# A change to a kernel

A Trainium2 kernel in Tile for eight cores. Each change is traced through the code before it is run; then its result is given, and at the end why.

## The inputs

From the reference program:

~~~python
kernel_name = 'mk_seq_postln_d1_jaxref_r4_c9b5e2'
~~~

The reference program's inputs, by name, type and shape, before any split over the cores:

~~~text
L0_attn_x: bfloat16 [8, 2048, 256]
L0_attn_Wq: bfloat16 [256, 256]
L0_attn_bq: bfloat16 [256]
L0_attn_Wk: bfloat16 [256, 256]
L0_attn_bk: bfloat16 [256]
L0_attn_Wv: bfloat16 [256, 256]
L0_attn_bv: bfloat16 [256]
L0_attn_Wo: bfloat16 [256, 256]
L0_attn_bo: bfloat16 [256]
L0_attn_rw: bfloat16 [16, 16, 64]
L0_ffn_Wg: bfloat16 [256, 1024]
L0_ffn_bg: bfloat16 [1024]
L0_ffn_Wu: bfloat16 [256, 1024]
L0_ffn_bu: bfloat16 [1024]
L0_ffn_Wd: bfloat16 [1024, 256]
L0_ffn_bd: bfloat16 [256]
L0_ffn_Wq: bfloat16 [256, 512]
L0_ffn_keys: bfloat16 [4, 64, 2, 64]
L0_ffn_down_embed: bfloat16 [1024, 256]
L0_ffn_up_embed: bfloat16 [1024, 256]
~~~

## The kernel

This version passes the check below.

~~~python
import concourse.bass as bass
import concourse.tile as tile
from concourse import mybir
from concourse.masks import make_identity
F32 = mybir.dt.float32
BF16 = mybir.dt.bfloat16
I32 = mybir.dt.int32
ALU = mybir.AluOpType
ACTF = mybir.ActivationFunctionType
AX = mybir.AxisListType
def input_shard_spec():
    return {"L0_attn_x": (("core_a", "core_b", "hbm"), None, None)}
def kernel(tc: tile.TileContext, ins: dict, outs: list) -> None:
    nc = tc.nc
    out = outs[0][:]
    x_in = ins["L0_attn_x"][:]
    A = lambda n: ins["L0_attn_" + n][:]
    Fi = lambda n: ins["L0_ffn_" + n][:]
    V, S, P, T = nc.vector, nc.scalar, nc.gpsimd, nc.tensor
    EPS = 1e-6
    LNEPS = 1e-5
    from contextlib import ExitStack
    with ExitStack() as st:
        pool = lambda name, bufs: st.enter_context(tc.sbuf_pool(name=name, bufs=bufs))
        psum = lambda name, bufs: st.enter_context(tc.psum_pool(name=name, bufs=bufs))
        cp = pool("const", 1)
        px = pool("px", 3)
        p2 = pool("p2", 2)
        pa_st = ExitStack()
        pa = pa_st.enter_context(tc.sbuf_pool(name="pa", bufs=1))
        pa3 = pa_st.enter_context(tc.sbuf_pool(name="pa3", bufs=3))
        ps_mm = psum("ps_mm", 4)
        ps_y = psum("ps_y", 1)
        ps_sm = psum("ps_sm", 2)
        ps_g = psum("ps_g", 1)
        MM = lambda: ps_mm.tile([128, 512], F32, name="mm", tag="mm")
        SM = lambda shape, dt, name: ps_sm.tile(shape, dt, name=name, tag="sm")
        Y2 = lambda: ps_y.tile([128, 512], F32, name="yy2", tag="yy2")
        warm = cp.tile([128, 1], F32, name="warm")
        P.memset(warm[:], 0.0)
        warm2 = cp.tile([128, 1], F32, name="warm2")
        S.activation(out=warm2[:], in_=warm[:], func=ACTF.Silu)
        wz = cp.tile([128, 128], BF16, name="wz")
        V.memset(wz[:], 0.0)
        wp_ = ps_y.tile([128, 512], F32, name="yy2", tag="yy2")
        for _ in range(22):
            T.matmul(wp_[:, 0:128], wz[:], wz[:], start=True, stop=True)
        x_sb = pa.tile([128, 16, 256], BF16, name="x_sb")
        xv = x_in[0].rearrange("(p t) d -> p t d", t=16)
        wk = cp.tile([128, 2, 256], BF16, name="wk")
        wv = cp.tile([128, 2, 256], BF16, name="wv")
        wq = cp.tile([128, 2, 256], BF16, name="wq")
        wo = cp.tile([128, 2, 256], BF16, name="wo")
        rwl = pa.tile([128, 2, 64], BF16, name="rwl")
        brow = cp.tile([128, 2, 256], BF16, name="brow")
        bcol_in = pa.tile([32, 128], BF16, name="bcol_in")
        bk_in = pa.tile([2, 128], BF16, name="bk_in")
        wg = cp.tile([128, 2, 1024], BF16, name="wg")
        wu = cp.tile([128, 2, 1024], BF16, name="wu")
        de = cp.tile([128, 8, 256], BF16, name="de")
        ue = cp.tile([128, 8, 256], BF16, name="ue")
        wd = cp.tile([128, 8, 256], BF16, name="wd")
        wfq = pa.tile([128, 2, 4, 2, 64], BF16, name="wfq")
        keys = pa.tile([128, 2, 128], BF16, name="keys")
        ident = cp.tile([128, 128], BF16, name="ident")
        make_identity(nc, ident[:])
        bvb = pa.tile([128, 256], BF16, name="bvb")
        cen = cp.tile([128, 2, 256], BF16, name="cen")
        P.memset(cen[:], -1.0 / 256)
        for dc in range(2):
            V.tensor_tensor(out=cen[:, dc, dc * 128:dc * 128 + 128], in0=cen[:, dc, dc * 128:dc * 128 + 128],
                            in1=ident[:], op=ALU.add)
        V.memset(brow[:], 0.0)
        w2 = lambda a: a.rearrange("(c p) e -> p c e", p=128)
        vec = lambda a: a.rearrange("(c p) -> c p", p=128)
        ld = nc.sync.dma_start
        ld2 = nc.scalar.dma_start
        ld(out=x_sb[:, 0:4, :], in_=xv[:, 0:4, :])
        ld2(out=wk[:], in_=w2(A("Wk")))
        ld(out=bk_in[:], in_=vec(A("bk")))
        ld2(out=bcol_in[16:18, :], in_=vec(A("bq")))
        ld(out=x_sb[:, 4:8, :], in_=xv[:, 4:8, :])
        ld2(out=rwl[:], in_=A("rw").rearrange("(c h) e f -> (h e) c f", c=2))
        ld(out=wv[:], in_=w2(A("Wv")))
        ld2(out=bcol_in[0:8, :], in_=vec(Fi("bg")))
        ld2(out=bcol_in[8:16, :], in_=vec(Fi("bu")))
        ld(out=x_sb[:, 8:12, :], in_=xv[:, 8:12, :])
        ld(out=wq[:], in_=w2(A("Wq")))
        ld(out=x_sb[:, 12:16, :], in_=xv[:, 12:16, :])
        ld(out=bvb[:], in_=A("bv").partition_broadcast(128))
        ld(out=wo[:], in_=w2(A("Wo")))
        ld(out=brow[0:1, 0, :], in_=A("bo").unsqueeze(0))
        ld(out=brow[0:1, 1, :], in_=Fi("bd").unsqueeze(0))
        ld(out=keys[:], in_=w2(Fi("keys").rearrange("h k p n -> (h k) (p n)")))
        for dc in range(2):
            src = Fi("Wq")[dc * 128:(dc + 1) * 128, :].rearrange("d (p h n) -> d p h n", p=2, h=4)
            for pp in range(2):
                ld(out=wfq[:, dc, :, pp, :], in_=src[:, pp])
        ld(out=de[:], in_=w2(Fi("down_embed")))
        ld(out=wg[:], in_=w2(Fi("Wg")))
        ld(out=wu[:], in_=w2(Fi("Wu")))
        ld(out=wd[:], in_=w2(Fi("Wd")))
        ld(out=ue[:], in_=w2(Fi("up_embed")))
        hm_i = cp.tile([128, 8], I32, name="hm_i")
        P.iota(hm_i[:], [[-16, 8]], base=0, channel_multiplier=1)
        hm1 = cp.tile([128, 8], BF16, name="hm1")
        hm = cp.tile([128, 8], BF16, name="hm")
        V.tensor_scalar(out=hm1[:], in0=hm_i[:], scalar1=0.0, scalar2=None, op0=ALU.is_ge)
        V.scalar_tensor_tensor(out=hm[:], in0=hm_i[:], scalar=15.0, in1=hm1[:], op0=ALU.is_le, op1=ALU.mult)
        rwb = cp.tile([128, 2, 8, 64], BF16, name="rwb")
        rwf = rwb[:].rearrange("p c h f -> p c (h f)")
        ones0 = cp.tile([128, 128], BF16, name="ones0")
        P.memset(ones0[:], 0.0)
        P.memset(ones0[0:1, :], 1.0)
        epsc = cp.tile([128, 128], BF16, name="epsc")
        P.memset(epsc[:], EPS)
        kvm = cp.tile([128, 8, 34], BF16, name="kvm")
        P.memset(kvm[:], 0.0)
        P.memset(kvm[0:64, :, 0:16], 1.0)
        P.memset(kvm[0:64, :, 32:33], 1.0)
        P.memset(kvm[64:128, :, 16:32], 1.0)
        P.memset(kvm[64:128, :, 33:34], 1.0)
        kio = cp.tile([128, 512], I32, name="kio")
        P.iota(kio[:], [[0, 8], [1, 64]], base=0, channel_multiplier=0)
        iotaJ = cp.tile([128, 128, 2], BF16, name="iotaJ")
        P.iota(iotaJ[:], [[1, 128], [0, 2]], base=0, channel_multiplier=0, allow_small_or_imprecise_dtypes=True)
        mhalf = cp.tile([128, 4], F32, name="mhalf")
        P.memset(mhalf[:], -0.5)
        iota8 = cp.tile([128, 8, 32], BF16, name="iota8")
        P.iota(iota8[:], [[1, 8], [0, 32]], base=0, channel_multiplier=0, allow_small_or_imprecise_dtypes=True)
        tokm = cp.tile([128, 4, 32], BF16, name="tokm")
        P.memset(tokm[:], 0.0)
        for q in range(4):
            P.memset(tokm[32 * q:32 * q + 32, q, :], 1.0)
        BG = lambda c: bcol[:, c:c + 1]
        BU = lambda c: bcol[:, 8 + c:9 + c]
        BQ = lambda m: bcol[:, 16 + m:17 + m]
        BK = lambda m: bkcol[:, m:m + 1]
        fold = pa.tile([128, 8, 128], F32, name="fold")
        def centre(w, n):
            h = 128
            P.tensor_tensor(out=fold[:, 0:n, 0:h], in0=w[:, :, 0:h], in1=w[:, :, h:2 * h], op=ALU.add)
            while h > 1:
                h //= 2
                P.tensor_tensor(out=fold[:, 0:n, 0:h], in0=fold[:, 0:n, 0:h], in1=fold[:, 0:n, h:2 * h], op=ALU.add)
            P.tensor_scalar(out=fold[:, 0:n, 0:1], in0=fold[:, 0:n, 0:1], scalar1=-1.0 / 256, scalar2=None, op0=ALU.mult)
            P.tensor_tensor(out=w[:], in0=w[:], in1=fold[:, 0:n, 0:1].to_broadcast([128, n, 256]), op=ALU.add)
        centre(wo, 2)
        centre(brow, 2)
        centre(wd, 8)
        centre(ue, 8)
        xT = cp.tile([128, 2, 2048], BF16, name="xT")
        vext = pa.tile([128, 16, 8, 34], BF16, name="vext")
        P.memset(vext[:, :, :, 32:34], 1.0)
        bcol = cp.tile([128, 18], F32, name="bcol")
        bkcol = cp.tile([128, 2], F32, name="bkcol")
        kvm2 = cp.tile([128, 8, 34], BF16, name="kvm2")
        P.memset(kvm2[:, :, 32:34], 0.0)
        epsn = cp.tile([128, 8, 2], BF16, name="epsn")
        P.memset(epsn[:], 1.0 / 128)
        kvx = ps_g.tile([128, 8, 34], F32, name="kvx", tag="g")
        deT = cp.tile([128, 2, 1024], BF16, name="deT")
        keyT = cp.tile([128, 2, 128], BF16, name="keyT")
        wfqT = cp.tile([128, 4, 256], BF16, name="wfqT")
        wsim = cp.tile([128, 2, 512], BF16, name="wsim")
        kvb = cp.tile([128, 8, 34], BF16, name="kvb")
        dp = st.enter_context(tc.tile_pool(name="land", bufs=1, space=bass.MemoryType.DRAM))
        every = [dp.tile([8, 128, 1024], BF16, name="every0"), dp.tile([8, 128, 512], BF16, name="every1")]
        lastland = [cp.tile([128, 8, 256], BF16, name="ll%d" % t) for t in range(4)]
        ET = mybir.EngineType
        qTs, qps = {}, {}
        def q_chunks(b, PS=None, dve=()):
            bs = slice(b * 512, b * 512 + 512)
            def qT_piece(m):
                if m == 0:
                    qTs[b] = p2.tile([128, 2, 512], BF16, name="qT")
                    qps[b] = p2.tile([128, 8, 512], BF16, name="qp")
                pp = (PS or MM)()
                for dc in range(2):
                    T.matmul(pp[:], wq[:, dc, m * 128:m * 128 + 128], xT[:, dc, bs], start=dc == 0, stop=dc == 1)
                S.activation(out=qTs[b][:, m, :], in_=pp[:], func=ACTF.Identity, bias=BQ(m), scale=1.0)
            def qp_piece(pr):
                m, r = pr // 4, pr % 4
                pp = (PS or MM)()
                T.matmul(pp[:], rwf[:, m, r * 128:r * 128 + 128], qTs[b][:, m, :], start=True, stop=True)
                if pr in dve:
                    V.tensor_scalar(out=qps[b][:, pr, :], in0=pp[:], scalar1=0.0, scalar2=None, op0=ALU.max)
                else:
                    S.activation(out=qps[b][:, pr, :], in_=pp[:], func=ACTF.Relu)
            return [lambda m=m: qT_piece(m) for m in range(2)] + [lambda p=p: qp_piece(p) for p in range(8)]
        def x_transpose(b):
            bs = slice(b * 512, b * 512 + 512)
            tp = SM([128, 2, 512], BF16, "tp")
            for t in range(4):
                for dc in range(2):
                    T.transpose(tp[:, dc, t * 128:t * 128 + 128], x_sb[:, 4 * b + t, dc * 128:dc * 128 + 128], ident[:])
            if b == 0:
                for dc in range(2):
                    V.tensor_copy(out=xT[:, dc, bs], in_=tp[:, dc])
            else:
                S.copy(out=xT[:, :, bs], in_=tp[:])
        kTs = {}
        def k_proj(b, m):
            bs = slice(b * 512, b * 512 + 512)
            if m == 0:
                kTs[b] = pa.tile([128, 2, 512], BF16, name="kT%d" % (b % 2))
            pp = MM()
            for dc in range(2):
                T.matmul(pp[:], wk[:, dc, m * 128:m * 128 + 128], xT[:, dc, bs], start=dc == 0, stop=dc == 1)
            S.activation(out=kTs[b][:, m, :], in_=pp[:], func=ACTF.Identity, bias=BK(m), scale=1.0)
        def v_pair(tt0):
            vp = Y2()
            for u in range(2):
                for dc in range(2):
                    T.matmul(vp[:, u * 256:u * 256 + 256], xT[:, dc, (tt0 + u) * 128:(tt0 + u) * 128 + 128], wv[:, dc, :],
                             start=dc == 0, stop=dc == 1)
            S.activation(out=vext[:, tt0:tt0 + 2, :, 0:32].rearrange("p t a b -> p (t a) b"),
                         in_=vp[:].rearrange("p (a b) -> p a b", b=32), func=ACTF.Copy)
        kpts = {}
        def k_feat(tt):
            b, t = tt // 4, tt % 4
            kpts[tt] = pa3.tile([128, 2, 4, 128], BF16, name="kpt")
            for m in range(2):
                pp = MM()
                T.matmul(pp[:], kTs[b][:, m, t * 128:t * 128 + 128], rwf[:, m, :], start=True, stop=True)
                V.tensor_scalar(out=kpts[tt][:, m].rearrange("p r f -> p (r f)"), in0=pp[:], scalar1=0.0, scalar2=EPS,
                                op0=ALU.max, op1=ALU.add)
        def kv_acc(tt):
            for pr in range(8):
                T.matmul(kvx[:, pr, :], kpts[tt][:, pr // 4, pr % 4, :], vext[:, tt, pr, :],
                         start=(tt == 0 and pr == 0), stop=tt == 15, skip_group_check=True)
        def wsim_part(dc, pp):
            wp = MM()
            for h in range(4):
                T.matmul(wp[:, h * 64:h * 64 + 64], wfqT[pp * 64:pp * 64 + 64, h, dc * 128:dc * 128 + 128],
                         keyT[pp * 64:pp * 64 + 64, h // 2, (h % 2) * 64:(h % 2) * 64 + 64], start=True, stop=True)
            S.copy(out=wsim[:, dc, pp * 256:pp * 256 + 256], in_=wp[:, 0:256])
        def deT_part(dc, half):
            tp = ps_mm.tile([128, 4, 128], BF16, name="tp2", tag="mm")
            for c in range(4):
                T.transpose(tp[:, c, :], de[:, half * 4 + c, dc * 128:dc * 128 + 128], ident[:])
            S.copy(out=deT[:, dc, half * 512:half * 512 + 512], in_=tp[:].rearrange("p a b -> p (a b)"))
        with tc.manual_schedule(engines={ET.PE, ET.Activation, ET.DVE}):
            x_transpose(0)
            bct = SM([128, 32], BF16, "bct")
            T.transpose(bct[:, 0:2], bk_in[:], ident[0:2, 0:2])
            V.tensor_copy(out=bkcol[:], in_=bct[:, 0:2])
            k_proj(0, 0)
            k_proj(0, 1)
            for c in range(2):
                V.tensor_tensor(out=rwb[:, c], in0=rwl[:, c].unsqueeze(1).to_broadcast([128, 8, 64]),
                                in1=hm[:].unsqueeze(2).to_broadcast([128, 8, 64]), op=ALU.mult)
            q0 = q_chunks(0, lambda: SM([128, 512], F32, "qps"))
            for tt in range(16):
                b = tt // 4
                if tt % 2 == 0:
                    v_pair(tt)
                if b < 3:
                    if tt % 4 == 1:
                        x_transpose(b + 1)
                    elif tt % 4 == 2:
                        k_proj(b + 1, 0)
                    elif tt % 4 == 3:
                        k_proj(b + 1, 1)
                    elif tt == 4:
                        bct = SM([128, 32], BF16, "bct")
                        T.transpose(bct[:, 0:18], bcol_in[0:18, :], ident[0:18, 0:18])
                        V.tensor_copy(out=bcol[:], in_=bct[:, 0:18])
                        q0.pop(0)()
                    elif tt == 8:
                        q0.pop(0)()
                else:
                    q0.pop(0)()
                k_feat(tt)
                if b == 3:
                    q0.pop(0)()
                if tt >= 2:
                    kv_acc(tt - 2)
            V.tensor_tensor(out=kvm2[:, :, 0:32], in0=bvb[:].rearrange("p (a b) -> p a b", b=32), in1=kvm[:, :, 0:32],
                            op=ALU.mult)
            kv_acc(14)
            tp = SM([128, 2, 128], BF16, "tp3")
            for c in range(2):
                T.transpose(tp[:, c, :], keys[:, c, :], ident[:])
            S.copy(out=keyT[:], in_=tp[:])
            kv_acc(15)
            t1 = pa.tile([128, 8, 34], F32, name="t1")
            V.tensor_tensor(out=t1[:], in0=kvm2[:], in1=kvx[:, :, 32:33].to_broadcast([128, 8, 34]), op=ALU.mult)
            kvf = pa.tile([128, 8, 34], F32, name="kvf")
            V.tensor_tensor(out=kvf[:], in0=kvx[:], in1=kvm[:], op=ALU.mult)
            V.tensor_tensor(out=kvb[:], in0=kvf[:], in1=t1[:], op=ALU.add)
            tp = SM([128, 4, 256], BF16, "tp4")
            for h in range(4):
                for dc in range(2):
                    T.transpose(tp[:, h, dc * 128:dc * 128 + 128], wfq[:, dc, h].rearrange("d p n -> d (p n)"), ident[:])
            S.copy(out=wfqT[:], in_=tp[:])
        pa_st.close()
        p3 = st.enter_context(tc.sbuf_pool(name="p3", bufs=3, reuse_waits="tile"))
        p4 = st.enter_context(tc.sbuf_pool(name="p4", bufs=4, reuse_waits="tile"))
        p5 = st.enter_context(tc.sbuf_pool(name="p5", bufs=2, reuse_waits="tile"))
        def ln_stats(yp):
            sq = p3.tile([128, 256], BF16, name="sq")
            ss = p3.tile([128, 1], F32, name="ss")
            S.activation(out=sq[:], in_=yp, func=ACTF.Square, accum_out=ss[:])
            rs = p3.tile([128, 1], F32, name="rs")
            P.tensor_scalar(out=rs[:], in0=ss[:], scalar1=1.0 / 256, scalar2=LNEPS, op0=ALU.mult, op1=ALU.add)
            P.tensor_tensor(out=rs[:], in0=rs[:], in1=mhalf[:, 0:1], op=ALU.pow)
            return rs[:]
        def ln_pair(b, ts):
            B = blk[b]
            mv = p3.tile([128, 2, 2], F32, name="mvp")
            for i, t in enumerate(ts):
                bst = p3.tile([128, 6], F32, name="bst")
                V.bn_stats(out=bst[:], in_=B.yp[t])
                V.bn_aggr(out=mv[:, i, :], in_=bst[:])
            rs = p3.tile([128, 2], F32, name="rsp")
            P.tensor_scalar(out=rs[:], in0=mv[:, :, 1], scalar1=LNEPS, scalar2=None, op0=ALU.add)
            P.tensor_tensor(out=rs[:], in0=rs[:], in1=mhalf[:, 0:2], op=ALU.pow)
            for i, t in enumerate(ts):
                B.ln[t] = rs[:, i:i + 1]
        class Blk:
            pass
        blk = [Blk() for _ in range(4)]
        def A1p(b, t):
            B = blk[b]
            if t == 0:
                B.ob = p2.tile([128, 4, 256], BF16, name="obf")
                B.oT = p2.tile([128, 2, 512], BF16, name="oT")
                B.x1 = p2.tile([128, 4, 256], BF16, name="x1")
                B.x1T = px.tile([128, 2, 512], BF16, name="x1T")
                B.tv = p2.tile([128, 2, 16, 8], F32, name="tv")
                B.yp, B.ln, B.at, B.sp = {}, {}, {}, {}
            qp = qps[b]
            if b == 0 and t >= 2:
                at = ps_mm.tile([128, 8, 34], F32, name="atm", tag="mm")
            else:
                at = SM([128, 8, 34], F32, "at")
            T.matmul(at[:], epsc[:], kvb[:], start=True, stop=False, skip_group_check=True)
            T.matmul(at[:, :, 32:34], epsc[:], epsn[:], start=False, stop=False, skip_group_check=True)
            for pr in range(8):
                T.matmul(at[:, pr, :], qp[:, pr, t * 128:t * 128 + 128], kvb[:, pr, :], start=False, stop=pr == 7,
                         skip_group_check=True)
            B.at[t] = at
        def A1v(b, t):
            B = blk[b]
            at = B.at[t]
            rn = p3.tile([128, 8, 2], F32, name="rn")
            V.reciprocal(out=rn[:], in_=at[:, :, 32:34])
            V.tensor_tensor(out=B.ob[:, t, :].rearrange("p (a h d) -> p a h d", a=8, h=2),
                            in0=at[:, :, 0:32].rearrange("p a (h d) -> p a h d", h=2),
                            in1=rn[:].unsqueeze(3).to_broadcast([128, 8, 2, 16]), op=ALU.mult)
        def A2(b, t):
            B = blk[b]
            tp = SM([128, 2, 128], BF16, "tpo")
            for dc in range(2):
                T.transpose(tp[:, dc, :], B.ob[:, t, dc * 128:dc * 128 + 128], ident[:])
            S.copy(out=B.oT[:, :, t * 128:t * 128 + 128], in_=tp[:])
        def A3p(b, t):
            B = blk[b]
            gs = slice(b * 512 + t * 128, b * 512 + t * 128 + 128)
            GB = lambda: ps_g.tile([128, 512], F32, name="gb", tag="g")
            YS = lambda: SM([128, 512], F32, "ys")
            yp = (MM if b else (Y2, GB, YS, YS)[t])()[:, 0:256]
            T.matmul(yp, ones0[:], brow[:, 0, :], start=True, stop=False)
            for dc in range(2):
                T.matmul(yp, xT[:, dc, gs], cen[:, dc, :], start=False, stop=False)
            for dc in range(2):
                T.matmul(yp, B.oT[:, dc, t * 128:t * 128 + 128], wo[:, dc, :], start=False, stop=dc == 1)
            B.yp[t] = yp
        def A3v(b, t):
            blk[b].ln[t] = ln_stats(blk[b].yp[t])
        def A3b(b, t):
            B = blk[b]
            rs = B.ln[t]
            S.activation(out=B.x1[:, t, :], in_=B.yp[t], func=ACTF.Copy, scale=rs)
        def A4(b, t):
            B = blk[b]
            if b == 0:
                tp = ps_mm.tile([128, 2, 128], BF16, name="tpm", tag="mm")
            else:
                tp = SM([128, 2, 128], BF16, "tpo")
            for dc in range(2):
                T.transpose(tp[:, dc, :], B.x1[:, t, dc * 128:dc * 128 + 128], ident[:])
            S.copy(out=B.x1T[:, :, t * 128:t * 128 + 128], in_=tp[:])
        def A5p(b, t):
            B = blk[b]
            sp = SM([128, 512], F32, "sim")
            for dc in range(2):
                T.matmul(sp[:], B.x1T[:, dc, t * 128:t * 128 + 128], wsim[:, dc, :], start=dc == 0, stop=dc == 1)
            B.sp[t] = sp
        def A5v(b, t):
            B = blk[b]
            sp = B.sp[t]
            pk = p5.tile([128, 512], I32, name="pk")
            V.scalar_tensor_tensor(out=pk[:], in0=sp[:].bitcast(I32), scalar=-64, in1=kio[:],
                                   op0=ALU.bitwise_and, op1=ALU.bitwise_or)
            pkf = pk[:].bitcast(F32)
            for pp in range(2):
                for h in range(4):
                    V.max(out=B.tv[:, pp, t * 4 + h, :], in_=pkf[:, (pp * 4 + h) * 64:(pp * 4 + h) * 64 + 64])
        def A1(b, t):
            A1p(b, t)
            A1v(b, t)
        def A3(b, t):
            A3p(b, t)
            A3v(b, t)
        def A5(b, t):
            A5p(b, t)
            A5v(b, t)
        SEGS = [(0, 1, 8, 0), (1, 2, 4, 8), (2, 4, 2, 12), (4, 8, 1, 16)]
        def K1(b):
            B = blk[b]
            tv = B.tv
            ti = p2.tile([128, 2, 16, 8], I32, name="ti")
            V.tensor_scalar(out=ti[:], in0=tv[:].bitcast(I32), scalar1=63, scalar2=None, op0=ALU.bitwise_and)
            tx = p2.tile([128, 16, 8], I32, name="tx")
            V.tensor_scalar(out=tx[:], in0=ti[:, 0], scalar1=64, scalar2=1023, op0=ALU.mult, op1=ALU.min)
            B.cv = p2.tile([128, 16, 20], F32, name="cv")
            B.cj = p2.tile([128, 16, 20], I32, name="cj")
            for (a0, a1, nb, off) in SEGS:
                na = a1 - a0
                shp = [128, 16, na, nb]
                P.tensor_tensor(out=B.cv[:, :, off:off + na * nb].rearrange("p g (a b) -> p g a b", a=na),
                                in0=tv[:, 0, :, a0:a1].unsqueeze(3).to_broadcast(shp),
                                in1=tv[:, 1, :, 0:nb].unsqueeze(2).to_broadcast(shp), op=ALU.add)
                V.tensor_tensor(out=B.cj[:, :, off:off + na * nb].rearrange("p g (a b) -> p g a b", a=na),
                                in0=tx[:, :, a0:a1].unsqueeze(3).to_broadcast(shp),
                                in1=ti[:, 1, :, 0:nb].unsqueeze(2).to_broadcast(shp), op=ALU.bitwise_or)
        def K2(b):
            B = blk[b]
            cpk = p2.tile([128, 16, 20], I32, name="cpk")
            V.scalar_tensor_tensor(out=cpk[:], in0=B.cv[:].bitcast(I32), scalar=-1024, in1=B.cj[:],
                                   op0=ALU.bitwise_and, op1=ALU.bitwise_or)
            B.sel = p2.tile([128, 16, 8], F32, name="sel")
            for g in range(16):
                V.max(out=B.sel[:, g, :], in_=cpk[:, g, :].bitcast(F32))
            B.df = p2.tile([128, 16, 8], F32, name="df")
            V.tensor_tensor(out=B.df[:], in0=B.sel[:], in1=B.sel[:, :, 0:1].to_broadcast([128, 16, 8]), op=ALU.subtract)
        def K3(b):
            B = blk[b]
            si = B.sel[:].rearrange("p a b -> p (a b)").bitcast(I32)
            li = p2.tile([128, 128], I32, name="li")
            V.tensor_scalar(out=li[:], in0=si, scalar1=127, scalar2=None, op0=ALU.bitwise_and)
            hi = p2.tile([128, 128], I32, name="hi")
            V.tensor_scalar(out=hi[:], in0=si, scalar1=7, scalar2=7, op0=ALU.logical_shift_right, op1=ALU.bitwise_and)
            lb = p2.tile([128, 128], BF16, name="lb")
            P.tensor_copy(out=lb[:], in_=li[:])
            hb = p2.tile([128, 128], BF16, name="hb")
            P.tensor_copy(out=hb[:], in_=hi[:])
            B.lb, B.hb = lb, hb
        def K4(b):
            B = blk[b]
            lb, hb = B.lb, B.hb
            B.lT = p2.tile([128, 4, 32], BF16, name="lT")
            hT = p2.tile([128, 4, 32], BF16, name="hT")
            V.transpose(B.lT[:].rearrange("p a b -> p (a b)"), lb[:])
            V.transpose(hT[:].rearrange("p a b -> p (a b)"), hb[:])
            sm = p2.tile([128, 16], F32, name="smx")
            V.tensor_reduce(out=sm[:], in_=B.ex[:], axis=AX.X, op=ALU.add)
            rc = p2.tile([128, 16], F32, name="rc")
            V.reciprocal(out=rc[:], in_=sm[:])
            pb = p2.tile([128, 16, 8], BF16, name="pb")
            V.tensor_tensor(out=pb[:], in0=B.ex[:], in1=rc[:].unsqueeze(2).to_broadcast([128, 16, 8]), op=ALU.mult)
            pT = p2.tile([128, 4, 32], BF16, name="pT")
            V.transpose(pT[:].rearrange("p a b -> p (a b)"), pb[:].rearrange("p a b -> p (a b)"))
            B.X = p2.tile([128, 4, 8, 32], BF16, name="X")
            V.tensor_tensor(out=B.X[:], in0=hT[:].unsqueeze(2).to_broadcast([128, 4, 8, 32]),
                            in1=iota8[:].unsqueeze(1).to_broadcast([128, 4, 8, 32]), op=ALU.is_equal)
            B.pm = p2.tile([128, 4, 4, 32], BF16, name="pm")
            P.tensor_tensor(out=B.pm[:], in0=pT[:].unsqueeze(2).to_broadcast([128, 4, 4, 32]),
                            in1=tokm[:].unsqueeze(1).to_broadcast([128, 4, 4, 32]), op=ALU.mult)
            B.Y, B.XP = {}, {}
        def onehot(b, s):
            B = blk[b]
            t, hh = s // 2, s % 2
            Y = p4.tile([128, 8, 128, 2], BF16, name="Y")
            lv = B.lT[:, t, hh * 16:hh * 16 + 16].rearrange("p (a b) -> p a b", b=2).unsqueeze(2)
            V.tensor_tensor(out=Y[:], in0=lv.to_broadcast([128, 8, 128, 2]),
                            in1=iotaJ[:].unsqueeze(1).to_broadcast([128, 8, 128, 2]), op=ALU.is_equal)
            B.Y[s] = Y
        def xprod(b, s):
            B = blk[b]
            t, hh = s // 2, s % 2
            if hh == 0:
                B.XP[t] = p3.tile([128, 8, 4, 32], BF16, name="XP")
            cs = slice(4 * hh, 4 * hh + 4)
            (V if hh and (b < 3 or t < 1) else P).tensor_tensor(out=B.XP[t][:, cs], in0=B.X[:, t, cs].unsqueeze(2).to_broadcast([128, 4, 4, 32]),
                            in1=B.pm[:, t].unsqueeze(1).to_broadcast([128, 4, 4, 32]), op=ALU.mult)
        def guz_gu(b, c):
            B = blk[b]
            if c == 0:
                B.hid = p2.tile([128, 8, 512], BF16, name="hid")
                B.Sz = p2.tile([128, 8, 512], BF16, name="Sz")
                B.ot = p2.tile([128, 4, 256], BF16, name="ot")
                B.y2, B.ln2, B.Pt, B.G = {}, {}, {}, {}
            cs_ = slice(c * 128, c * 128 + 128)
            x1T = B.x1T
            gp = MM()
            for dc in range(2):
                T.matmul(gp[:], wg[:, dc, cs_], x1T[:, dc, :], start=dc == 0, stop=dc == 1)
            sg = p3.tile([128, 512], BF16, name="sg")
            S.activation(out=sg[:], in_=gp[:], func=ACTF.Silu, bias=BG(c), scale=1.0)
            up = MM()
            for dc in range(2):
                T.matmul(up[:], wu[:, dc, cs_], x1T[:, dc, :], start=dc == 0, stop=dc == 1)
            us = p3.tile([128, 512], BF16, name="us")
            S.activation(out=us[:], in_=up[:], func=ACTF.Identity, bias=BU(c), scale=1.0)
            P.tensor_tensor(out=B.hid[:, c, :], in0=us[:], in1=sg[:], op=ALU.mult)
        def guz_z(b, c):
            B = blk[b]
            zp = MM()
            for dc in range(2):
                T.matmul(zp[:], deT[:, dc, c * 128:c * 128 + 128], B.x1T[:, dc, :], start=dc == 0, stop=dc == 1)
            S.activation(out=B.Sz[:, c, :], in_=zp[:], func=ACTF.Silu)
        def Gp(b, s):
            B = blk[b]
            t, hh = s // 2, s % 2
            if hh == 0:
                B.Pt[t] = p2.tile([128, 8, 4, 2, 16], BF16, name="Pt")
            if b < 3 or s == 0:
                G = ps_g.tile([128, 8, 4, 16], F32, name="G", tag="g")
            else:
                G = ps_mm.tile([128, 8, 4, 16], F32, name="G", tag="mm")
            for i in range(16):
                T.matmul(G[:, :, :, i], B.Y[s][:, i // 2, :, i % 2], B.XP[t][:, :, :, hh * 16 + i], start=True, stop=True)
            B.G[s] = G
            if b >= 2:
                B.G[s] = p5.tile([128, 8, 4, 16], BF16, name="gs")
                S.copy(out=B.G[s][:], in_=G[:])
        def Gv(b, s):
            B = blk[b]
            t, hh = s // 2, s % 2
            Szv = B.Sz[:].rearrange("p c (t q h s) -> p c t q h s", t=4, q=4, h=2)
            V.tensor_tensor(out=B.Pt[t][:, :, :, hh, :], in0=B.G[s][:], in1=Szv[:, :, t, :, hh, :], op=ALU.mult)
        def y2_mlp(b, t):
            B = blk[b]
            ts = slice(t * 128, t * 128 + 128)
            YS = lambda: SM([128, 512], F32, "ys")
            yp = (YS if b == 3 and t % 2 == 0 else Y2)()[:, 0:256]
            T.matmul(yp, ones0[:], brow[:, 1, :], start=True, stop=False)
            for dc in range(2):
                T.matmul(yp[:, dc * 128:dc * 128 + 128], B.x1T[:, dc, ts], ident[:], start=False, stop=False)
            for c in range(8):
                T.matmul(yp, B.hid[:, c, ts], wd[:, c, :], start=False, stop=False)
            B.y2[t] = yp
        def y2_exp(b, t):
            B = blk[b]
            yp = B.y2[t]
            for c in range(8):
                T.matmul(yp, B.Pt[t][:, c].rearrange("p q h s -> p (q h s)"), ue[:, c, :], start=False, stop=c == 7)
        def y2_v(b, t):
            blk[b].ln2[t] = ln_stats(blk[b].y2[t])
        def ln2_apply(b, t):
            B = blk[b]
            rs = B.ln2[t]
            S.activation(out=B.ot[:, t, :], in_=B.y2[t], func=ACTF.Copy, scale=rs)
        grp = [list(range(8))]
        cch = []
        outr = out.rearrange("r (p t) d -> r p t d", t=16)
        outp = out.rearrange("r (p t) d -> p r t d", t=16)
        lands = []
        def send(cc, i, land, b, t0, t1):
            ot = blk[b].ot[:, t0:t1, :].rearrange("p t d -> p (t d)")
            T0, T1 = 4 * b + t0, 4 * b + t1
            in_dram = any(land is e for e in every)
            if in_dram:
                land = land[:]
            inc = cc.remote_dma_broadcast_einops(land, ot, remote_sem=cc.sems[i],
                                                 repeat="R p f -> S R p f" if in_dram else "R p f -> S p R f")
            cc.wait_inc(cc.sems[i], inc, acquire=[land])
            if in_dram:
                ld(out=outr[:, :, T0:T1, :].rearrange("r p t d -> r p (t d)"), in_=land)
            else:
                ld(out=outp[:, :, T0:T1, :].rearrange("p r t d -> p r (t d)"), in_=land)
        def send_first():
            with tc.collective(replica_groups=grp, shared_outs=[every[0][:]], sems=1) as cc:
                send(cc, 0, every[0], 0, 0, 4)
        def open_sends():
            lands.extend([cp.tile([128, 8, 512], BF16, name="xT"), p2.tile([128, 8, 512], BF16, name="qp"),
                          p2.tile([128, 2, 8, 256], BF16, name="qp")])
            cm = tc.collective(replica_groups=grp, shared_outs=[e[:] for e in every[1:] + lands + lastland], sems=9)
            cch.append((cm, cm.__enter__()))
        def send_tile(t):
            send(cch[0][1], 4 + t, lastland[t][:], 3, t, t + 1)
        def expk(b):
            B = blk[b]
            B.ex = p2.tile([128, 16, 8], F32, name="ex")
            S.activation(out=B.ex[:], in_=B.df[:], func=ACTF.Exp)
        with tc.manual_schedule(engines={ET.PE, ET.Activation, ET.DVE, ET.Pool}):
            q1 = q_chunks(1, dve=range(8))
            nq = lambda: q1.pop(0)()
            for t in range(4):
                A1p(0, t)
            A1v(0, 0)
            A1v(0, 1)
            A2(0, 0)
            A1v(0, 2)
            A2(0, 1)
            A3p(0, 0)
            A1v(0, 3)
            A2(0, 2)
            A3p(0, 1)
            A2(0, 3)
            nq()
            A3p(0, 2)
            A3p(0, 3)
            ln_pair(0, (0, 1))
            ln_pair(0, (2, 3))
            nq()
            for i in range(2):
                wsim_part(0, i)
            deT_part(0, 0)
            A3b(0, 0)
            A3b(0, 1)
            nq()
            for i in range(2):
                wsim_part(1, i)
            A4(0, 0)
            A4(0, 1)
            nq()
            A3b(0, 2)
            A3b(0, 3)
            nq()
            deT_part(1, 0)
            A4(0, 2)
            A4(0, 3)
            for p in range(-1, 3):
                qn = q_chunks(p + 3) if p + 3 < 4 else []
                a = p + 2 if p < 2 else None
                for k in range(8):
                    t, hh = k // 2, k % 2
                    inA = lambda i: a is not None and 0 <= i < 4
                    if p == 1 and k == 7:
                        open_sends()
                    if p >= 0:
                        Gp(p, k)
                    if k < 4:
                        A5p(p + 1, k)
                    if p < 0 and 1 <= k < 3:
                        deT_part(k - 1, 1)
                    if p < 0 and k == 0:
                        guz_gu(0, 0)
                        for _ in range(3):
                            nq()
                        guz_z(0, 0)
                        for _ in range(2):
                            nq()
                    if inA(k):
                        A1p(a, k)
                    if hh == 0:
                        if t > 0 and p >= 0:
                            y2_v(p, t - 1)
                        elif t == 0 and p > 0:
                            y2_v(p - 1, 3)
                    if inA(k - 3):
                        A3v(a, k - 3)
                    if inA(k - 4):
                        A4(a, k - 4)
                    if p >= 0 or k > 0:
                        guz_gu(p + 1, k)
                    if k == 5:
                        expk(p + 1)
                    if inA(k - 1):
                        A2(a, k - 1)
                    if inA(k - 3):
                        A3b(a, k - 3)
                    if p >= 0 and hh == 1:
                        y2_mlp(p, t)
                    if p >= 0 or k > 0:
                        guz_z(p + 1, k)
                    for _ in range(2 if k >= 6 else 1):
                        if qn:
                            qn.pop(0)()
                    if p >= 0 and k == 0:
                        Gv(p, k)
                    if inA(k):
                        A1v(a, k)
                    if p >= 0 and k > 0:
                        Gv(p, k)
                    if k < 4:
                        A5v(p + 1, k)
                    if inA(k - 2):
                        A3p(a, k - 2)
                    if p >= 0 and hh == 1:
                        y2_exp(p, t)
                    if k == 3:
                        K1(p + 1)
                    elif k == 4:
                        K2(p + 1)
                        K3(p + 1)
                    elif k == 6:
                        K4(p + 1)
                    if p >= 0 and k < 6:
                        xprod(p, k + 2)
                        onehot(p, k + 2)
                    elif k >= 6:
                        xprod(p + 1, k - 6)
                        onehot(p + 1, k - 6)
                    if hh == 0:
                        if t > 0 and p >= 0:
                            ln2_apply(p, t - 1)
                        elif t == 0 and p > 0:
                            ln2_apply(p - 1, 3)
                    elif k == 1 and p == 1:
                        send_first()
                    elif k == 1 and p == 2:
                        send(cch[0][1], 0, lands[0][:], 1, 0, 2)
                        send(cch[0][1], 1, every[1], 1, 2, 4)
                    elif k == 5 and p == 2:
                        send(cch[0][1], 2, lands[1][:], 2, 0, 2)
                    elif k == 7 and p == 2:
                        send(cch[0][1], 3, lands[2][:, 0], 2, 2, 3)
            def one(s):
                if s < 8:
                    onehot(3, s)
            def two(t):
                xprod(3, 2 * t)
                xprod(3, 2 * t + 1)
            Gp(3, 0)
            y2_v(2, 3)
            one(2)
            xprod(3, 2)
            ln2_apply(2, 3)
            send(cch[0][1], 8, lands[2][:, 1], 2, 3, 4)
            Gp(3, 1)
            y2_mlp(3, 0)
            Gv(3, 0)
            one(3)
            xprod(3, 3)
            two(2)
            Gv(3, 1)
            one(4)
            for t in range(4):
                if t < 3:
                    Gp(3, 2 * t + 2)
                y2_exp(3, t)
                if t < 3:
                    Gv(3, 2 * t + 2)
                    one(2 * t + 5)
                    Gp(3, 2 * t + 3)
                    y2_mlp(3, t + 1)
                    Gv(3, 2 * t + 3)
                    one(2 * t + 6)
                y2_v(3, t)
                ln2_apply(3, t)
                send_tile(t)
                if t == 0:
                    two(3)
            cch[0][0].__exit__(None, None, None)
~~~

## The check

Each version is built for the chip and then run in the instruction-level simulator with its race detector on. The run must end, and the outputs must be finite and agree with the reference within bounds. A version can fail by a data race, a semaphore race, a deadlock, NaN or inf, wrong values, a read of memory that it has not written, or a refusal by the build. The simulator fills memory that was never written with NaN and refuses most reads of bytes that still belong to an earlier tile. Tile gives a tile its slot at its first write; tiles of one tag take their slots in the order in which the code first writes them, while other ready work may be reordered; a deadlock over slots is found when the kernel is built.

## Change 1, to the kernel above

~~~diff
--- before.py
+++ after.py
@@ -484,7 +484,7 @@
             if hh == 0:
                 B.XP[t] = p3.tile([128, 8, 4, 32], BF16, name="XP")
             cs = slice(4 * hh, 4 * hh + 4)
-            (V if hh and (b < 3 or t < 1) else P).tensor_tensor(out=B.XP[t][:, cs], in0=B.X[:, t, cs].unsqueeze(2).to_broadcast([128, 4, 4, 32]),
+            (V if hh and (b < 3 or t < 2) else P).tensor_tensor(out=B.XP[t][:, cs], in0=B.X[:, t, cs].unsqueeze(2).to_broadcast([128, 4, 4, 32]),
                             in1=B.pm[:, t].unsqueeze(1).to_broadcast([128, 4, 4, 32]), op=ALU.mult)
         def guz_gu(b, c):
             B = blk[b]
@@ -536,7 +536,7 @@
             B = blk[b]
             ts = slice(t * 128, t * 128 + 128)
             YS = lambda: SM([128, 512], F32, "ys")
-            yp = (YS if b == 3 and t % 2 == 0 else Y2)()[:, 0:256]
+            yp = (YS if b == 3 and t != 1 else Y2)()[:, 0:256]
             T.matmul(yp, ones0[:], brow[:, 1, :], start=True, stop=False)
             for dc in range(2):
                 T.matmul(yp[:, dc * 128:dc * 128 + 128], B.x1T[:, dc, ts], ident[:], start=False, stop=False)
@@ -625,10 +625,14 @@
             A4(0, 2)
             A4(0, 3)
             for p in range(-1, 3):
-                qn = q_chunks(p + 3) if p + 3 < 4 else []
+                qn = q_chunks(p + 3, dve=()) if p + 3 < 4 else []
                 a = p + 2 if p < 2 else None
                 for k in range(8):
                     t, hh = k // 2, k % 2
+                    def qpop():
+                        for _ in range(2 if k >= 6 else 1):
+                            if qn:
+                                qn.pop(0)()
                     inA = lambda i: a is not None and 0 <= i < 4
                     if p == 1 and k == 7:
                         open_sends()
@@ -636,8 +640,6 @@
                         Gp(p, k)
                     if k < 4:
                         A5p(p + 1, k)
-                    if p < 0 and 1 <= k < 3:
-                        deT_part(k - 1, 1)
                     if p < 0 and k == 0:
                         guz_gu(0, 0)
                         for _ in range(3):
@@ -647,6 +649,8 @@
                             nq()
                     if inA(k):
                         A1p(a, k)
+                    if p < 0 and 1 <= k < 3:
+                        deT_part(k - 1, 1)
                     if hh == 0:
                         if t > 0 and p >= 0:
                             y2_v(p, t - 1)
@@ -668,9 +672,7 @@
                         y2_mlp(p, t)
                     if p >= 0 or k > 0:
                         guz_z(p + 1, k)
-                    for _ in range(2 if k >= 6 else 1):
-                        if qn:
-                            qn.pop(0)()
+                    qpop()
                     if p >= 0 and k == 0:
                         Gv(p, k)
                     if inA(k):
@@ -716,20 +718,21 @@
             def two(t):
                 xprod(3, 2 * t)
                 xprod(3, 2 * t + 1)
+            xprod(3, 2)
             Gp(3, 0)
             y2_v(2, 3)
             one(2)
-            xprod(3, 2)
+            xprod(3, 3)
             ln2_apply(2, 3)
             send(cch[0][1], 8, lands[2][:, 1], 2, 3, 4)
             Gp(3, 1)
             y2_mlp(3, 0)
             Gv(3, 0)
             one(3)
-            xprod(3, 3)
             two(2)
             Gv(3, 1)
             one(4)
+            y2_mlp(3, 1)
             for t in range(4):
                 if t < 3:
                     Gp(3, 2 * t + 2)
@@ -738,7 +741,8 @@
                     Gv(3, 2 * t + 2)
                     one(2 * t + 5)
                     Gp(3, 2 * t + 3)
-                    y2_mlp(3, t + 1)
+                    if t < 2:
+                        y2_mlp(3, t + 2)
                     Gv(3, 2 * t + 3)
                     one(2 * t + 6)
                 y2_v(3, t)
~~~

### Trace

1. Hunks, in order.
- `xprod`: for b = 3 the DVE now takes hh = 1 at t = 1 as well as t = 0. Affects tag XP (p3, 3 slots), inputs `B.X`, `B.pm`.
- `y2_mlp`: for b = 3, t = 3 moves from tag yy2 (1 bank) to tag sm (2 banks).
- `q_chunks(p + 3, dve=())`: an argument; `qpop` is a new closure over `k` and `qn`.
- `deT_part(k - 1, 1)` at p = -1, k = 1, 2 moves behind `A1p(a, k)`. Tags mm and sm.
- `qpop()` replaces the inline loop.
- Tail: `xprod(3, 2)` moves ahead of `Gp(3, 0)`, `xprod(3, 3)` moves up behind `one(2)`.
- `y2_mlp(3, 1)` moves ahead of the t loop; inside it, `y2_mlp(3, t + 2)` for t < 2.

2. The new engine for `xprod(3, 3)`. The operands are `B.X[:, 1, 4:8]`, `B.pm[:, 1]` and `B.XP[1][:, 4:8]`, all bf16 SBUF tiles on 128 partitions, broadcast to [128, 4, 4, 32]. A DVE tensor_tensor with both inputs starting at partition 0 is legal, and the Trainium skill's hang rule for inputs in different quadrants is not met. `B.X` is written by the DVE and `B.pm` by Pool in `K4(3)` at p = 2, k = 6, so both writers precede it. Sharing the port pair with Pool costs time, not correctness. Columns 0:4 come from Pool and 4:8 from the DVE, so the two writes are disjoint, and `Gp(3, 2)` and `Gp(3, 3)` read both through tile dependencies.

3. Does the earlier `xprod(3, 2)` take an XP slot still in use? First writes run XP(2,2), XP(2,3), XP(3,0), XP(3,1), XP(3,2), XP(3,3) over 3 slots. XP(3,0) comes from `xprod(p + 1, k - 6)` at p = 2, k = 6 and 7. XP(3,1) therefore takes the slot of XP(2,2), whose readers are `Gp(2, 4)` and `Gp(2, 5)`, written before the tail. XP(3,2) in `two(2)` takes that of XP(2,3), read by `Gp(2, 6)` and `Gp(2, 7)`. XP(3,3) in `two(3)` takes that of XP(3,0), read by `Gp(3, 0)` and `Gp(3, 1)`, both ahead on PE. No wait points forward in program order.

4. DVE order in the tail: `one(2)`, `xprod(3, 3)`, `Gv(3, 0)`, `one(3)`, `Gv(3, 1)`, `one(4)`. Could `xprod(3, 3)` block `Gv(3, 0)` in a cycle? It needs only X, pm and the slot from step 3, none of which depends on `Gv(3, 0)`. Y has 4 slots: `one(2)` reuses Y(2,6), `one(3)` reuses Y(2,7), `one(4)` reuses Y(3,0), freed by `Gp(3, 0)`, and `one(5)` reuses Y(3,1), freed by `Gp(3, 1)`. The tag gs has 2 slots: `Gp(3, 2)` needs `Gv(3, 0)` done, which is earlier on the DVE. No cycle there.

5. PSUM for `y2_mlp`. PE order is now Gp(3,0), Gp(3,1), mlp(3,0), mlp(3,1), Gp(3,2), exp(3,0), Gp(3,3), mlp(3,2), Gp(3,4), exp(3,1), Gp(3,5), mlp(3,3), Gp(3,6), exp(3,2), Gp(3,7), exp(3,3).
- mlp(3,0): an sm slot. The earlier sm tiles are the sim tiles (3,2) and (3,3), read by `A5v` at p = 2, k = 2 and 3.
- mlp(3,1): the only yy2 slot, held by y2(2,3). Its last reader is `ln2_apply(2, 3)`, written before `Gp(3, 1)`.
- mlp(3,2): the second sm slot.
- mlp(3,3): the sm slot of y2(3,0), freed by `ln2_apply(3, 0)`.

6. Is y2(3,0) still live when mlp(3,3) wants its bank? At t = 0 the code writes `y2_exp(3, 0)`, `y2_v(3, 0)`, `ln2_apply(3, 0)`; mlp(3,3) is written at t = 1 behind `Gp(3, 5)`. The wait points back. ACT reaches `ln2_apply(3, 0)` after the copies for Gp(3,2) and Gp(3,3), which need `Gv(3, 0)` and `Gv(3, 1)`, and after rs from Pool. Pool before that holds `two(2)` and whatever send 8 puts there; neither depends on mlp(3,3). It closes without a cycle.

7. Accumulation. Does an interleaved group clear another's bits? The Trainium skill's PSUM page says a `first_mm` matmul clears its whole bank over the quadrants written. The open groups at once are y2(3,0) in sm, y2(3,1) in yy2 and y2(3,2) in the other sm bank; later y2(3,1), y2(3,2) and y2(3,3) in yy2 and both sm banks. The G matmuls with `start=True` use the g bank for s = 0 and mm banks afterwards. No open group shares a bank, so `y2_exp` adds to what `y2_mlp` left.

8. Does every t get exactly one `y2_mlp` before its `y2_exp`? t = 0 and 1 before the loop, t = 2 in trip 0, t = 3 in trip 1; exp(3,2) and exp(3,3) come in trips 2 and 3. `B.hid`, `B.x1T` and `B.y2` for b = 3 are set by `guz_gu(3, 0..7)` during p = 2. Counts agree.

9. Pool order. `xprod(3, 2)` now precedes the rs arithmetic of `y2_v(2, 3)`. It needs X, pm and the XP(2,2) slot, so Pool does not wait on `ln2_apply(2, 3)`. `xprod(3, 3)` leaves Pool; its waits move to the DVE with it. Sends keep their order and indices 8, 4, 5, 6, 7.

10. The deT move at p = -1. `A1p(1, k)` takes sm, since only b = 0 uses mm; `deT_part` takes mm. Within each tag the first-write order is unchanged. At k = 1 sim(0,1) needs `A1v(1, 0)` and at(1,1) needs `A5v(0, 0)`, both on the DVE at k = 0, neither dependent on deT half 1. Is deT half 1 written before use? It is read by `guz_z(0, c)` for c ≥ 4 at k ≥ 4, and written at k = 1, 2. `qps[1]` is complete: 5 chunks before the loop and 5 at k = 0, ahead of `A1p(1, 0)`.

11. `qpop`. It is called within the same trip, so `k` and `qn` hold that trip's values. Pops are 1 for k = 0 to 5 and 2 for k = 6, 7, which makes 10, the length of `q_chunks`. `dve=()` is the default value, so nothing changes.

12. Weighing. The riskiest new access is mlp(3,3) overwriting the bank of y2(3,0). `ln2_apply(3, t)` at t = 0, written one trip before it, closes that. The other waits point backward in program order, engine and operand rules hold, and no read loses its writer. The forecast is that the version passes.

Verdict before the run: it passes the check (chance of passing: 92 in 100).

### Result

The version passed the check.

## Why change 1 passed

A near version deadlocked:

~~~text
concourse.bass_interp.DeadlockException: Deadlock detected!
Tile tpo_1096 (needed by I-1097, InstMatmult from kernel.py::356) is waiting for a slot of tag 'sm' of pool 'ps_sm' (bufs=2); all of that tag's slots are held by at_1074, sim_1065.
If the tiles on a line above must be live at the same time, raise bufs= for their tag or give some of them another tag.
Core 0, ins I-1098, InstMatmult from kernel.py::356 deadlocked waiting for instruction I-1097, InstMatmult from kernel.py::356 to start in instruction I-1098
Core 0, ins I-1099, InstTensorCopy from kernel.py::357 deadlocked waiting for instruction I-1098, InstMatmult from kernel.py::356 to complete in instruction I-1099
[cut]
~~~

From that version to this one:

~~~diff
--- before.py
+++ after.py
@@ -626,8 +626,12 @@
             A4(0, 3)
             for p in range(-1, 3):
-                qn = q_chunks(p + 3, dve=range(8) if p < 0 else ()) if p + 3 < 4 else []
+                qn = q_chunks(p + 3, dve=()) if p + 3 < 4 else []
                 a = p + 2 if p < 2 else None
                 for k in range(8):
                     t, hh = k // 2, k % 2
+                    def qpop():
+                        for _ in range(2 if k >= 6 else 1):
+                            if qn:
+                                qn.pop(0)()
                     inA = lambda i: a is not None and 0 <= i < 4
                     if p == 1 and k == 7:
@@ -637,6 +641,4 @@
                     if k < 4:
                         A5p(p + 1, k)
-                    if p < 0 and 1 <= k < 3:
-                        deT_part(k - 1, 1)
                     if p < 0 and k == 0:
                         guz_gu(0, 0)
@@ -648,4 +650,6 @@
                     if inA(k):
                         A1p(a, k)
+                    if p < 0 and 1 <= k < 3:
+                        deT_part(k - 1, 1)
                     if hh == 0:
                         if t > 0 and p >= 0:
@@ -669,7 +673,5 @@
                     if p >= 0 or k > 0:
                         guz_z(p + 1, k)
-                    for _ in range(2 if k >= 6 else 1):
-                        if qn:
-                            qn.pop(0)()
+                    qpop()
                     if p >= 0 and k == 0:
                         Gv(p, k)
~~~

The easiest break is at p = -1, in the queues of PE and DVE. Per k, PE runs `A5p(p + 1, k)` and `A1p(a, k)`, which take both slots of tag `sm`, then `A2(a, k - 1)`, whose `tpo` needs one back, and later the popped `q_chunks` piece. DVE frees those slots in `A1v(a, k)` and `A5v(p + 1, k)`, both written behind the pop.

The near version's `dve=range(8) if p < 0 else ()` sends each Relu to DVE through `if pr in dve:`. From k = 2, after the two `qT_piece` pops, DVE waits there for a matmul that PE has queued behind `tpo`. `tpo` waits for `sm`, and `sm` waits for DVE. The message agrees: `tpo_1096` waits for `sm`, "held by at_1074, sim_1065". That it is `A2` at k = 2 is likely; the message prints no k.

With `dve=()` the Relu is an `S.activation`. ACT does it after the `A2` copy, so DVE reaches `A1v` and `A5v` freely. The deT move touches tag `mm`, not `sm`, and `qpop` pops the same count at the same place.

The rule comes from the code's queue order and the message: an engine's instruction must not stand ahead of slot releases it indirectly waits for.

On a chip. No chip run of this version is shown, and a pass in the simulator leaves that open.

The trace in hindsight. The forecast was right. Step 11 decided the place the near version exposes: `dve=()` equals the default, so the Relus stay on ACT. It closed this by equality and did not follow `tpo` in `A2` against the two `sm` slots; step 10 examined only sim and at.

Two steps contain a false statement that leaves the verdict standing. Step 7 counts three groups open at once; by the PE order of step 5, `y2_exp(3, 0)` closes y2(3,0) before mlp(3,2) starts, and `y2_exp(3, 1)` closes y2(3,1) before mlp(3,3) starts, so at most two are open, in different banks. Step 8 says `guz_gu` sets `B.x1T` for b = 3; `A1p(3, 0)` makes that tile and `A4(3, t)` fills it, at p = 1, and `guz_gu` only reads it. Recounted: 5 + 5 pops for `q1`, 6 + 4 = 10 for `qn`, the XP slots of step 3, the Y slots of step 4 and the PE order of step 5 all agree with the code.

Step 9 rests on nothing left out. Step 6 left open "whatever send 8 puts there"; `cc.wait_inc` by default holds no engine. The pass settles the `y2_mlp` bank doubts for the simulator only.

To carry over. When an evacuation is moved to another engine or popped at another place in a manual schedule, check whether it stands ahead of that engine's releases of a slot for which PE waits before issuing the matmul it reads.
